# A change to a kernel

A Trainium2 kernel in raw Bass. Each change is traced through the code before it is run; then its result is given, and at the end why.

## The inputs

From the reference program:

~~~python
kernel_name = 'mk_adaln_d2_jaxref_r8_750dd2'
~~~

The reference program's inputs, by name, type and shape:

~~~text
L0_attn_x: float32 [16, 256, 128]
L0_attn_A: float32 [16]
L0_attn_W_b: float32 [16, 128]
L0_attn_b_b: float32 [16]
L0_attn_W_c: float32 [128, 16]
L0_attn_b_c: float32 [128]
L0_attn_D: float32 [128]
L0_attn_W_t: float32 [1, 128]
L0_attn_b_t: float32 [1]
L0_attn_W_o: float32 [128, 128]
L0_attn_b_o: float32 [128]
L0_ffn_gate_weight: float32 [8, 128]
L0_ffn_gate_up_proj: float32 [8, 256, 128]
L0_ffn_down_proj: float32 [8, 128, 128]
L0_ffn_similarity_matrix: float32 [8, 8]
L0_c: float32 [16, 128]
L0_wmod: float32 [128, 768]
L1_attn_w_q: float32 [128, 128]
L1_attn_w_k: float32 [128, 128]
L1_attn_w_v: float32 [128, 128]
L1_attn_w_o: float32 [128, 128]
L1_attn_rel_emb: float32 [65, 8]
L1_ffn_Wr1: float32 [128, 32]
L1_ffn_br1: float32 [32]
L1_ffn_Wr2: float32 [32, 8]
L1_ffn_br2: float32 [8]
L1_ffn_Ws1: float32 [128, 512]
L1_ffn_bs1: float32 [512]
L1_ffn_Ws2: float32 [512, 128]
L1_ffn_bs2: float32 [128]
L1_ffn_We1: float32 [8, 128, 512]
L1_ffn_be1: float32 [8, 512]
L1_ffn_We2: float32 [8, 512, 128]
L1_ffn_be2: float32 [8, 128]
L1_c: float32 [16, 128]
L1_wmod: float32 [128, 768]
~~~

## The kernel

This version passes the check below. Parts that the changes do not touch are left out, as marked.

~~~python
from contextlib import ExitStack
import concourse.bass as bass
from concourse import mybir
F32 = mybir.dt.float32
BF16 = mybir.dt.bfloat16
U32 = mybir.dt.uint32
ALU = mybir.AluOpType
ACT = mybir.ActivationFunctionType
AX = mybir.AxisListType.X
P = 128
B, S, D = 16, 256, 128
TOK = B * S
NT = TOK // P
CH = 512
NC = TOK // CH
TPC = CH // P
N = 16
H, HD = 16, 8
REL = 32
EPS = 1e-5
NEG = -1e18
# ... lines 22 to 25 left out
THRESHOLD = 0.7
RANK_AT = 0
# ... lines 28 to 36 stand in the diff
OB = I1 + I1 + KB1
GT = 256
UT = 4
NG = (2 * TOK + E * (GT - 1)) // GT
FULL = (NG - 1) // UT
# ... lines 42 to 44 left out
def build(nc, A, out):
    ctx = ExitStack()
    with ctx:
        def sb(name, shape, dt=F32):
            return ctx.enter_context(nc.sbuf_tensor("sb_" + name, shape, dt))
        def sem(name):
            return ctx.enter_context(nc.semaphore(name))
        bank = [ctx.enter_context(nc.psum_tensor(f"bank{i}", [P, 512], F32)) for i in range(8)]
# ... lines 53 to 57 left out
        identb = sb("identb", [P, P], BF16)
        ones = sb("ones", [P, P])
# ... lines 60 to 68 left out
        XN = sb("XN", [P, 2, TPC, D])
        epsc = sb("epsc", [P, 1])
        TMP = sb("TMP", [P, 2, CH])
        ARENA = 154 * 1024 // 4
        arena = sb("arena", [P, ARENA])
        class Region:
            def __init__(self, at=0):
                self.at = at
            def take(self, n, dt=F32):
                words = n if dt == F32 else (n + 1) // 2
                v = arena[:, self.at:self.at + words]
                self.at += words
                assert self.at <= ARENA, self.at * 4
                return v if dt == F32 else v.bitcast(BF16)
        R = Region()
# ... lines 84 to 86 left out
        R = Region(dense_base)
# ... lines 88 to 105 left out
        R = Region(dense_base)
# ... lines 107 to 126 left out
        R = Region(moe_base)
# ... lines 128 to 145 left out
        R = Region(moe_units)
# ... lines 147 to 152 left out
        R = Region(dense_base)
# ... lines 154 to 158 left out
        RT_2 = R.take(2 * CH).rearrange("p (s n) -> p s n", s=2)
        QR = R.take(2 * CH).rearrange("p (s n) -> p s n", s=2)
        KR = R.take(2 * CH).rearrange("p (s n) -> p s n", s=2)
        HI = R.take(4 * CH, BF16).rearrange("p (s w n) -> p s w n", s=2, w=2)
        LO = R.take(4 * CH, BF16).rearrange("p (s w n) -> p s w n", s=2, w=2)
# ... lines 164 to 177 stand in the diff
        rel0r = R.take(HD)
        rel0c = R.take(1)
# ... lines 180 to 194 stand in the diff
        CX = R.take(2 * CH).rearrange("p (s n) -> p s n", s=2)
        selp = R.take(NP * P).rearrange("p (c n) -> p c n", c=NP)
        woT1 = R.take(D)
        gD = scratch("gates", [4, B, D])
        qD = scratch("q_parts", [H, 3 * HD, TOK], BF16)
        kD = scratch("k_parts", [H, 3 * HD, TOK], BF16)
        vD = scratch("v_rows", [TOK, H * VW])
        cD = scratch("context", [H * VW, TOK])
        rD = scratch("context_rel", [P, TOK])
# ... lines 204 to 227 left out
        s_y = sem("s_y")
# ... lines 229 to 254 left out
        s_zero = sem("s_zero")
        s_din = sem("s_din")
        s_din7 = sem("s_din7")
# ... lines 258 to 264 stand in the diff
        s_bl = sem("s_bl")
        s_r1 = sem("s_r1")
        s_mx = sem("s_mx")
# ... lines 268 to 270 left out
        s_mr = sem("s_mr")
        s_r2 = sem("s_r2")
        s_ex = sem("s_ex")
        s_pv = sem("s_pv")
        s_pe = sem("s_pe")
        s_rl = sem("s_rl")
        s_re = sem("s_re")
        s_cst = [sem("s_cst0"), sem("s_cst1")]
        s_rst = sem("s_rst")
# ... lines 280 to 316 left out
        def wait(eng, s, v):
            if isinstance(v, int) and v <= 0:
                return
            eng.wait_ge(s, v)
        @block.sync
        def _(sp):
            n = [0]
            def const(dst, src):
                sp.dma_start(dst, src).then_inc(s_const, 16)
                n[0] += 1
            sp.dma_start(cT[:, :, :], A["cT"]).then_inc(s_cw, 16)
            sp.dma_start(wmod[:, :, :], A["wmod"]).then_inc(s_cw, 16)
            for c in range(NC):
                sp.dma_start(X[:, c * TPC:(c + 1) * TPC, :],
                             A["x"][c * CH:(c + 1) * CH, :].rearrange("(t p) d -> p t d", p=P)).then_inc(s_x[c], 16)
# ... lines 332 to 343 left out
            assert n[0] == 12
            half = NG * GT // 8
            for x in range(8):
                sp.dma_start(xsD[x * half:(x + 1) * half, :], A["padding"]).then_inc(s_pad, 16)
            for dst, src in ((relk[:, :, :], A["relk"]), (GTf[0:25, :], A["gt"]), (rel0r[:, :], A["rel0r"]),
# ... lines 349 to 356 stand in the diff
            sp.dma_start(GATE[:, :, :, :].rearrange("p g b f -> p (g b f)"),
                         gD[0:2].rearrange("g b f -> (g b f)").partition_broadcast(P)).then_inc(s_gld, 16)
            sp.wait_ge(s_yr, NC)
            for dst, src in ((gateT[:, :], A["gateT"]), (sim[:, :, :], A["sim"]), (iota[:, :], A["iota"])):
                sp.dma_start(dst, src).then_inc(s_wm[0], 16)
            def w0_load(e, k):
                sp.dma_start(W0[:, k, :], A["w0"][e]).then_inc(s_w[0][k], 16)
# ... lines 364 to 370 left out
            sp.dma_start(GATE[:, :, :, :].rearrange("p g b f -> p (g b f)"),
                         gD[2:4].rearrange("g b f -> (g b f)").partition_broadcast(P)).then_inc(s_gld, 16)
# ... lines 373 to 386 stand in the diff
                sp.wait_ge(s_v, c + 1)
                k = c % 2
                for w, dst, parts in ((0, qD, (HI, HI, LO)), (1, kD, (HI, LO, HI))):
                    for r, src in enumerate(parts):
                        sp.dma_start(dst[:, HD * r:HD * (r + 1), c * CH:(c + 1) * CH], src[:, k, w, :]
                                     ).then_inc(s_qst[k], 16)
                sp.dma_start(vD[c * CH:(c + 1) * CH, :].rearrange("(t p) n -> p t n", p=P),
# ... lines 394 to 411 stand in the diff
                    s, hb = w % 2, w // 2
# ... lines 413 to 440 stand in the diff
            sp.dma_start(DN[0:H * (NP - 1), :], values[:, HD, 0:part].rearrange("h (c t) -> c h t", c=NP - 1)
                         ).then_inc(s_din, 16)
            sp.dma_start(selp[:, :, :], A["selp"]).then_inc(s_wo, 16)
            sp.dma_start(woT1[:, :], A["woT1"]).then_inc(s_wo, 16)
            for k, (lo, hi) in enumerate(((0, 2 * CH), (2 * CH, part))):
                sp.dma_start(C1[:, lo:hi], values[:, 0:HD, lo:hi]).then_inc(s_cin[k], 16)
                sp.dma_start(R1[:, lo:hi], rD[:, lo:hi]).then_inc(s_cin[k], 16)
            store_values(NP - 1)
            for k in range(2):
                sp.wait_ge(s_cst[k], 16 * 8 * NP)
# ... lines 451 to 457 stand in the diff
                sp.dma_start(dst, src).then_inc(s_wm[1], 16)
            for dst, src in ((rowid[:, :, :], A["rowid"]), (steps[:, :, :], A["steps"]), (below[:, :], A["below"])):
                sp.dma_start(dst, src).then_inc(s_wm[1], 16)
            sp.wait_ge(s_yr, 2 * NC)
            sp.dma_start(W1S[:, :], A["w1s"]).then_inc(s_sw, 16)
            def load_tile(j, k):
# ... lines 464 to 466 left out
                sp.dma_start(W1[:, k, :], A["w1"][bass.ds(e, 1)].rearrange("o p n -> p (o n)")).then_inc(s_ew[k], 16)
# ... lines 468 to 481 left out
            for c in range(NC):
                for k in range(2):
                    at = k * TOK + c * CH
                    sp.dma_start(YG[k][:, c * TPC:(c + 1) * TPC, :],
                                 yD[at:at + CH, :].rearrange("(t p) d -> p t d", p=P)).then_inc(s_yl[c], 16)
# ... lines 487 to 492 left out
        def _(pool):
            nc.gpsimd.memset(WBpad[:, 0:112], 0.0)
            nc.gpsimd.memset(WBpad[:, 128:240], 0.0)
# ... lines 496 to 503 stand in the diff
                xs = X[:, c * TPC:(c + 1) * TPC, :].rearrange("p t f -> p (t f)")
                nc.gpsimd.tensor_tensor(xs, xs, TMP[:, c % 2, :], ALU.add).then_inc(s_yr, 1)
            for c in range(NC):
                residual(c, c)
            for c in range(NC):
# ... lines 509 to 517 left out
                nc.gpsimd.tensor_tensor(xs, xs, TMP[:, c % 2, :], ALU.add).then_inc(s_r0, 1)
            for c in range(NC):
                k = c % 2
                pool.wait_ge(s_rot, 5 * c + 2)
                wait(pool, s_lo, 2 * (c - 1))
# ... lines 523 to 565 left out
            for c in range(NC):
                pool.wait_ge(s_yl[c], 32)
                cs = slice(c * TPC, (c + 1) * TPC)
                nc.gpsimd.tensor_tensor(YG[1][:, cs, :], YG[1][:, cs, :],
                                        w2[:, cs].unsqueeze(2).to_broadcast([P, TPC, D]), ALU.mult).then_inc(s_y2, 1)
        @block.scalar
        def _(act):
            act.wait_ge(s_cw, 32)
            nc.scalar.activation(scT[:, :, :], cT[:, :, :], ACT.Silu).then_inc(s_cm, 1)
            def layer_norm(n, then=None):
                l, first = n // 2, 3 * (n % 2)
# ... lines 577 to 600 left out
            def moe0(i, first):
                for j in range(2 * NC):
                    u = i * 2 * NC + j
                    act.wait_ge(s_up[0], u + 1)
                    wait(act, s_hm, u - 1)
# ... lines 606 to 610 left out
            for c in range(NC):
                k = c % 2
                if c >= 2:
                    act.wait_ge(s_qst[k], 16 * 7 * (c // 2))
# ... lines 615 to 652 stand in the diff
                    wait(act, s_m1, c)
                    nc.scalar.activation(RT1[0:32, c % 2, :], bank[3 + c % 2][0:32, :], ACT.Relu, bias=br1[0:32, :]
# ... lines 655 to 665 left out
            for c in range(NC):
                wait(act, s_sdn, c - 1)
# ... lines 668 to 673 left out
            def hidden(j, k):
                wait(act, s_dn[1], j - 1)
# ... lines 676 to 687 left out
            for c in range(NC):
                act.wait_ge(s_yl[c], 32)
                for t in range(TPC):
                    T = c * TPC + t
# ... lines 692 to 694 left out
        def _(dve):
# ... lines 696 to 738 left out
            def normalise(n):
                dve.wait_ge(s_sd, n + 1)
                link(v.reciprocal(RSTD[:, :], SD[:, :]))
                for c in range(NC):
                    wait(dve, s_tr, n * NC + c - 1)
                    for t in range(TPC):
                        T = c * TPC + t
# ... lines 746 to 856 left out
            def accumulate(m, u, j, src):
                c = j % NC
                dve.wait_ge(s_dn[m], u + 1)
                wait(dve, s_acc[m], u - NC + 1 + (NC if m else 0))
                for t in range(TPC):
                    T = c * TPC + t
# ... lines 863 to 866 left out
            def step_weights(m, i, table, e0, n):
                wait(dve, s_acc[m], e0)
                ins = v.tensor_copy(wstep[:, 0:n, :], table)
                ins.then_inc(s_ws[m], 1)
            def moe0(i, last=False):
                step_weights(0, i, WD[:, bass.ds(2 * i, 2), :], i * 2 * NC, 2)
                dve.wait_ge(s_ws[0], i + 1)
                for j in range(2 * NC):
                    u = i * 2 * NC + j
                    dve.wait_ge(s_act[0], u + 1)
                    wait(dve, s_dn[0], u - 1)
# ... lines 878 to 888 left out
                statistics(c)
# ... lines 890 to 896 stand in the diff
            link(v.tensor_tensor(GTf[0:25, :], GTf[0:25, :], GTB[0:25, :], ALU.subtract))
            link(v.tensor_scalar(GTf[0:25, :], GTf[0:25, :], half_mask[0:25, :], None, ALU.mult))
            link(v.tensor_scalar(rel0c[0:25, :], half_mask[0:25, :], -1.0, 1.0, ALU.mult, ALU.add))
            v.scalar_tensor_tensor(out=GTB[0:25, :], in0=GTB[0:25, :], scalar=rel0c[0:25, :], in1=GTf[0:25, :],
# ... lines 901 to 907 left out
            for c in range(NC):
# ... lines 909 to 923 left out
                wait(dve, s_lo, 2 * (c - 1))
# ... lines 925 to 929 left out
                for t in range(TPC):
                    ins = v.tensor_tensor(VT[:, k, t, :].rearrange("p (h v) -> p h v", v=VW)[:, :, 0:HD],
                                          bank[4][:, t * D:(t + 1) * D].rearrange("p (h v) -> p h v", v=HD),
# ... lines 933 to 953 stand in the diff
                dve.wait_ge(s_tm, i + 1)
# ... lines 955 to 978 stand in the diff
                    dve.wait_ge(s_din7, 16)
                    v.reciprocal(DR7[0:H, :], DN7[0:H, :]).then_inc(s_dr, 1)
                if c < NC:
                    dve.wait_ge(s_cr, c + 1)
# ... lines 983 to 988 stand in the diff
                if c >= 2:
# ... lines 990 to 1008 left out
            v.tensor_copy(tot[:, :].unsqueeze(2), IN[:, :, NT - 1:NT]).then_inc(s_tot, 1)
# ... lines 1010 to 1046 left out
            def tile_in(j, k):
                dve.wait_ge(s_xp, j + 1)
                if not isinstance(j, int) or j >= UT:
                    dve.wait_ge(s_yo[k], 32 * (j // UT) if isinstance(j, int) else step[0] * 32 + (32 if k < step[1] else 0))
                v.tensor_copy(rid[:, k, :].unsqueeze(2), XR[:, k, :, D:RW])
                wait(dve, s_up[1], 2 * (j - 1))
                v.tensor_copy(XT[:, k % 2, :], bank[4 + k % 2][:, 0:GT]).then_inc(s_xt, 1)
            def results(j, k):
                dve.wait_ge(s_dn[1], j + 1)
                v.tensor_tensor(YS[:, k, :, :], bank[6 + k % 2][:, 0:GT].rearrange("p (r n) -> p r n", r=2),
                                W1[:, k, OB:OB + D].unsqueeze(1).to_broadcast([P, 2, D]), ALU.add).then_inc(s_ys, 1)
# ... lines 1058 to 1068 left out
            last = FULL * UT
# ... lines 1070 to 1082 left out
        def _(pe):
            mm = nc.tensor.matmul
# ... lines 1085 to 1087 left out
            for l in range(2):
                for m in range(6):
                    at = (l * 6 + m) * B
                    mm(bank[0][:, at:at + B], wmod[:, l, m * D:(m + 1) * D], scT[:, l, :], start=True, stop=True)
            for l in range(2):
                for g, m in ((0, 2), (1, 5)):
                    at = (2 * l + g) * D
# ... lines 1095 to 1111 left out
            mm(bank[5][:, 0:D], ones[0:1, :], crow[0:1, :], start=True, stop=True).then_inc(s_y0, 1)
# ... lines 1113 to 1120 left out
            for c in range(NC):
                pe.wait_ge(s_hs, c // 4 + 1)
                wait(pe, s_gt, c - 1)
                for t in range(TPC):
                    T = c * TPC + t
                    b = T // 2
                    dst = bank[6 + c % 2][:, t * D:(t + 1) * D]
                    at = (T % 2) * P
# ... lines 1129 to 1141 left out
            mm(bank[7][:, 0:E], ones[:, :], cnt[:, :], start=True, stop=True).then_inc(s_cnt, 1)
            def down0(u, j):
                k = (j // NC) % 2
                pe.wait_ge(s_hm, u + 1)
                wait(pe, s_acc[0], u - 1)
# ... lines 1147 to 1150 left out
            def moe0(i):
                for j in range(2 * NC):
# ... lines 1153 to 1156 left out
                    wait(pe, s_hm, u - 1)
# ... lines 1158 to 1168 left out
            for c in range(NC):
                pe.wait_ge(s_hT, 3 * NC)
                for w in range(4):
                    if c:
                        pe.wait_ge(s_rot, 5 * (c - 1) + w + 1)
                    mm(bank[w][:, :], Wqkv[:, w, :], chunk(hT, c), start=True, stop=True).then_inc(s_pj, 1)
                wait(pe, s_v, c)
                for t in range(TPC):
                    T = c * TPC + t
# ... lines 1178 to 1235 stand in the diff
                wait(pe, s_nm, i)
                for g in range(2):
# ... lines 1238 to 1313 stand in the diff
            pe.wait_ge(s_dr, 1)
            for c in range(NC + 1):
                if c < NC:
                    wait(pe, s_cx, c - 1)
                    if c < NC - 1:
                        rows = slice(0, H * (NP - 1))
                        ins = mm(bank[c % 2][:, :], selp[rows, c, :], DR[rows, :], start=True, stop=True)
                    else:
                        pe.wait_ge(s_dr, 2)
                        ins = mm(bank[c % 2][:, :], selp[0:H, 0, :], DR7[0:H, :], start=True, stop=True)
                    ins.then_inc(s_db, 1)
                if c:
# ... lines 1326 to 1331 stand in the diff
                    ins.then_inc(s_y, 1)
            def route(c):
                if 1 <= c <= NC:
                    pe.wait_ge(s_hT, 3 * NC + c)
                    wait(pe, s_relu, c - 2)
# ... lines 1337 to 1340 left out
                if c >= 2:
                    pe.wait_ge(s_relu, c - 1)
                    for t in range(TPC):
                        T = (c - 2) * TPC + t
# ... lines 1345 to 1351 left out
            for c in range(NC):
                if c >= 2:
                    pe.wait_ge(s_rows, 2 * (c - 1))
                for t in range(TPC):
                    T = c * TPC + t
# ... lines 1357 to 1366 left out
            for c in range(NC + 1):
# ... lines 1368 to 1377 left out
                if c:
                    pe.wait_ge(s_sact, c * KB1)
                    wait(pe, s_sout, c - 2)
# ... lines 1381 to 1386 left out
            def transpose_tile(j, k, arrived):
                pe.wait_ge(s_xr[k], arrived)
                wait(pe, s_xt, j - 1)
# ... lines 1390 to 1392 left out
            def up_tile(j, k, arrived):
                pe.wait_ge(s_xt, j + 1)
                pe.wait_ge(s_ew[k], arrived)
                for b in range(KB1):
                    if b % 2 == 0:
                        wait(pe, s_act[1], (j - 2) * KB1 + b + 2)
# ... lines 1399 to 1402 left out
            def down_tile(j, k):
                pe.wait_ge(s_act[1], (j + 1) * KB1)
                wait(pe, s_ys, j - 1)
                for r in range(2):
                    for b in range(KB1):
                        ins = mm(bank[6 + k % 2][:, r * D:(r + 1) * D], HMT[:, k % 2, b, r * P:(r + 1) * P],
                                 W1[:, k, I1 + b * D:I1 + (b + 1) * D], start=(b == 0), stop=(b == KB1 - 1),
                                 skip_group_check=True)
# ... lines 1411 to 1423 left out
            last = FULL * UT
# ... lines 1425 to 1431 left out
def constants():
# ... lines 1433 to 1436 left out
    token = (np.arange(NT)[None, :] * P + np.arange(P)[:, None]).astype(np.float32)
    k["rowid"] = np.stack([token, token + np.float32(TOK)], axis=1)
    count = np.arange(64, dtype=np.float32)
    k["steps"] = np.tile(np.stack([count, count * np.float32(GT)])[None], (P, 1, 1))
    k["padding"] = np.zeros((NG * GT // 8, RW), dtype=np.float32)
# ... lines 1442 to 1448 stand in the diff
        k["selp"][c, :, c] = np.eye(H, dtype=np.float32)[:, :, None]
    k["selp"] = k["selp"].reshape(NP * H, NP, H * HD)
    low = np.zeros((25, 1), np.float32)
# ... lines 1452 to 1524 left out
~~~

## The check

Each version is built for the chip and then run in the instruction-level simulator with its race detector on. The run must end, and the outputs must be finite and agree with the reference within bounds. A version can fail by a data race, a semaphore race, a deadlock, NaN or inf, wrong values, a read of memory that it has not written, or a refusal by the build. The simulator fills memory that was never written with NaN and refuses most reads of bytes that still belong to an earlier tile.

## Change 1, to the kernel above

~~~diff
--- before.py
+++ after.py
@@ -28,9 +28,11 @@
 NP = B // 2
 HS = 2 * H
 X0 = 160
-QB = X0 + P
-RING = 3
-RING2 = 5
+BQ = 2 * REL
+BG = 8
+PQ = S + P
+RING = 5
+BATCH = 3
 VW = HD + 1
 LOWEST = -3e38
 W1W = I1 + I1 + KB1 + D
@@ -164,14 +166,13 @@
         VT = R.take(2 * TPC * H * VW).rearrange("p (s t n) -> p s t n", s=2, t=TPC)
         before_attention = max(R.at, scan_end, moe0_end)
         R = Region(0)
-        BH = R.take(HS * QB, BF16).rearrange("p (h q) -> p h q", h=HS)
-        BL = R.take(HS * QB, BF16).rearrange("p (h q) -> p h q", h=HS)
-        PT1 = R.take(HS * P).rearrange("p (h q) -> p h q", h=HS)
-        PT0 = R.take(HS * S).rearrange("p (h q) -> p h q", h=HS)
-        early = R.at
-        assert early >= before_attention
-        QG = R.take(HS * S, BF16).rearrange("p (h q) -> p h q", h=HS)
-        KG = R.take(HS * S, BF16).rearrange("p (h q) -> p h q", h=HS)
+        BH = R.take(2 * HS * BQ, BF16).rearrange("p (m q) -> p m q", q=BQ)
+        BL = R.take(2 * HS * BQ, BF16).rearrange("p (m q) -> p m q", q=BQ)
+        PT = R.take(HS * PQ).rearrange("p (h q) -> p h q", h=HS)
+        VS = R.take(TPC * H * VW).rearrange("p (t h v) -> p t h v", t=TPC, h=H)
+        early = max(R.at, before_attention)
+        R = Region(early)
+        QG, KG = [[R.take(HS * S, BF16).rearrange("p (h q) -> p h q", h=HS) for _ in range(2)] for _ in range(2)]
         relk = R.take(X0 * HD).rearrange("p (x d) -> p x d", d=HD)
         GTf = R.take(X0 + P)
         GTB = R.take(X0 + P, BF16)
@@ -180,15 +181,13 @@
         MX0 = R.take(HS * 8).rearrange("p (h b) -> p h b", h=HS)
         MX1 = R.take(HS * 4).rearrange("p (h b) -> p h b", h=HS)
         NM = R.take(2 * 32, BF16).rearrange("p (c n) -> p c n", c=2)
-        VS = R.take(TPC * H * VW).rearrange("p (t h v) -> p t h v", t=TPC, h=H)
-        CTS = R.take(2 * CH).rearrange("p (s n) -> p s n", s=2)
-        RS = R.take(HS * 64).rearrange("p (h i) -> p h i", h=HS)
+        CTS = [TMP[:, 0, :], TMP[:, 1, :]] + [XN[:, k, :, :].rearrange("p t d -> p (t d)") for k in range(2)]
+        RS = R.take(2 * HS * REL).rearrange("p (m a) -> p m a", a=REL)
         half_mask = R.take(1)
         attn_end = R.at
-        R = Region(0)
+        R = Region(early)
         C1 = R.take(TOK)
         R1 = R.take(TOK)
-        R = Region(early)
         DN = R.take(CH)
         DR = R.take(CH)
         DN7, DR7 = R.take(CH), R.take(CH)
@@ -258,7 +257,7 @@
         s_cr = sem("s_cr")
         s_tab = sem("s_tab")
         s_tb = sem("s_tb")
-        s_in = sem("s_in")
+        s_in = [sem("s_in0"), sem("s_in1")]
         s_vin = sem("s_vin")
         s_gen = sem("s_gen")
         s_bh = sem("s_bh")
@@ -349,8 +348,9 @@
                              (rel0c[0:25, :], A["rel0c"]), (half_mask[0:25, :], A["lowrows"])):
                 sp.dma_start(dst, src).then_inc(s_tab, 16)
             sp.wait_ge(s_zero, 1)
-            sp.dma_start(QG[24:25, :, :], A["onesrow"]).then_inc(s_tab, 16)
-            sp.dma_start(KG[25:26, :, :], A["onesrow"]).then_inc(s_tab, 16)
+            for k in range(2):
+                sp.dma_start(QG[k][24:32, :, :], A["qrows"]).then_inc(s_tab, 16)
+                sp.dma_start(KG[k][24:32, :, :], A["krows"]).then_inc(s_tab, 16)
             sp.wait_ge(s_gg, 1)
             sp.dma_start(gD.rearrange("g b f -> b g f"), GG[:, :, :]).then_inc(s_gst, 16)
             sp.wait_ge(s_gst, 16)
@@ -373,14 +373,12 @@
             for dst, src in ((Wqkv[:, :, :], A["wqkv"]), (ropes[:, :, :], A["ropes"]), (rel0[:, :], A["rel0"]),
                              (relv[:, :], A["rel0r"])):
                 sp.dma_start(dst, src).then_inc(s_wp, 16)
-            def load_pair(i, first):
+            def load_pair(i, k):
                 at = i * CH
-                if not first:
-                    sp.wait_ge(s_r2, i * 24)
-                for dst, src in ((QG, qD), (KG, kD)):
+                for dst, src in ((QG[k], qD), (KG[k], kD)):
                     sp.dma_start(dst[0:3 * HD, :, :].rearrange("p (h s) q -> p h (s q)", h=H),
-                                 src[:, :, bass.ds(at, CH)].rearrange("h r t -> r h t")).then_inc(s_in, 16)
-                sp.dma_start(QG[25:26, :, :], A["zerorow"]).then_inc(s_in, 16)
+                                 src[:, :, bass.ds(at, CH)].rearrange("h r t -> r h t")).then_inc(s_in[k], 16)
+                sp.dma_start(QG[k][25:26, :, :], A["zerorow"]).then_inc(s_in[k], 16)
             for c in range(NC):
                 sp.wait_ge(s_hi, 2 * (c + 1))
                 sp.wait_ge(s_lo, 2 * (c + 1))
@@ -394,18 +392,17 @@
                              VT[:, k, :, :]).then_inc(s_qst[k], 16)
                 if c == 1:
                     sp.wait_ge(s_qst[0], 16 * 7)
-                    load_pair(0, True)
+                    load_pair(0, 0)
             for k in range(2):
                 sp.wait_ge(s_qst[k], 16 * 7 * NC // 2)
-            def load_values(i, first):
-                if not first:
-                    sp.wait_ge(s_pv, i * 4)
+            def load_values(i):
+                wait(sp, s_pv, i * 4)
                 sp.dma_start(VS[:, :, :, :].rearrange("p t h v -> p t (h v)"),
                              vD[bass.ds(i * CH, CH), :].rearrange("(t p) n -> p t n", p=P)).then_inc(s_vin, 16)
-            def move_maxima(i):
+            def move_maxima(i, k):
                 sp.wait_ge(s_nm, i + 1)
                 for g in range(2):
-                    sp.dma_start(QG[25:26, g * H:(g + 1) * H, :].rearrange("o h q -> o (h q)"),
+                    sp.dma_start(QG[k][25:26, g * H:(g + 1) * H, :].rearrange("o h q -> o (h q)"),
                                  NM[:, g, :]).then_inc(s_mr, 16)
             def store_values(i):
                 for w in range(4):
@@ -413,28 +410,37 @@
                     sp.wait_ge(s_pe, i * 4 + w + 1)
                     at = i * CH + s * S
                     for j in range(4):
-                        src = CTS[32 * j:32 * j + VW, w % 2, :].rearrange("v (g q) -> v g q", g=2)
+                        src = CTS[w][32 * j:32 * j + VW, :].rearrange("v (g q) -> v g q", g=2)
                         sp.dma_start(
                             cD.rearrange("(g j v) t -> j v g t", g=4, j=4)[j, :, 2 * hb:2 * hb + 2, bass.ds(at, S)],
                             src).then_inc(s_cst[w % 2], 16)
             def store_relative(i):
                 sp.wait_ge(s_re, i * 4 + 4)
                 for s in range(2):
-                    for j in range(4):
-                        sp.dma_start(
-                            rD.rearrange("(h d) t -> d h t", h=H)[:, :, bass.ds(i * CH + s * S + 64 * j, 64)],
-                            RS[32 * j:32 * j + HD, :, :].rearrange("d (h s) i -> d h s i", s=2)[:, :, s, :]
-                        ).then_inc(s_rst, 16)
-            load_values(0, True)
-            move_maxima(0)
-            with sp.Fori(1, NP) as i:
-                load_pair(i, False)
+                    for t in (1, 0):
+                        for j in range(4):
+                            at = i * CH + s * S + t * P + 32 * j
+                            sp.dma_start(
+                                rD.rearrange("(h d) t -> d h t", h=H)[:, :, bass.ds(at, REL)],
+                                RS[32 * j:32 * j + HD, :, :].rearrange("d (h s t) a -> d h s t a", s=2, t=2)
+                                [:, :, s, t, :]).then_inc(s_rst, 16)
+            def pair_moves(i, k, last=False):
+                if not last:
+                    sp.wait_ge(s_r2, i * 24)
+                    load_pair(i + 1, 1 - k)
+                move_maxima(i, k)
+                store_relative(i - 1)
                 store_values(i - 1)
-                load_values(i, False)
-                move_maxima(i)
-                store_relative(i - 1)
+                load_values(i)
+            load_values(0)
+            load_pair(1, 1)
+            move_maxima(0, 0)
+            with sp.Fori(1, NP - 2, 2) as i:
+                pair_moves(i, 1)
+                pair_moves(i + 1, 0)
+            pair_moves(NP - 1, 1, last=True)
             sp.wait_ge(s_r2, 24 * NP)
-            for s, k in ((s_cst[0], 16 * 8), (s_cst[1], 16 * 8), (s_rst, 16 * 8)):
+            for s, k in ((s_cst[0], 16 * 8), (s_cst[1], 16 * 8), (s_rst, 16 * 16)):
                 sp.wait_ge(s, k * (NP - 1))
             part = (NP - 1) * CH
             values = cD.rearrange("(h v) t -> h v t", v=VW)
@@ -451,7 +457,7 @@
             sp.dma_start(DN7[0:H, :], values[:, HD, part:TOK]).then_inc(s_din7, 16)
             sp.dma_start(chunk(C1, NP - 1), values[:, 0:HD, part:TOK]).then_inc(s_cin[2], 16)
             store_relative(NP - 1)
-            sp.wait_ge(s_rst, 16 * 8 * NP)
+            sp.wait_ge(s_rst, 16 * 16 * NP)
             sp.dma_start(chunk(R1, NP - 1), chunk(rD, NP - 1)).then_inc(s_cin[2], 16)
             for dst, src in ((Wr1[:, :], A["wr1"]), (Wr2[0:33, :], A["wr2"]), (br1[0:32, :], A["br1"]),
                              (iota[:, :], A["iota"])):
@@ -496,8 +502,10 @@
             nc.gpsimd.memset(WTpad[:, 0:112], 0.0)
             nc.gpsimd.memset(WTpad[:, 128:240], 0.0)
             nc.gpsimd.memset(ones[:, :], 1.0).then_inc(s_set, 1)
-            nc.gpsimd.memset(QG[:, :, :].bitcast(F32), 0.0)
-            nc.gpsimd.memset(KG[:, :, :].bitcast(F32), 0.0).then_inc(s_zero, 1)
+            nc.gpsimd.memset(QG[0][:, :, :].bitcast(F32), 0.0)
+            nc.gpsimd.memset(KG[0][:, :, :].bitcast(F32), 0.0)
+            nc.gpsimd.memset(QG[1][:, :, :].bitcast(F32), 0.0)
+            nc.gpsimd.memset(KG[1][:, :, :].bitcast(F32), 0.0).then_inc(s_zero, 1)
             nc.gpsimd.memset(ACC[:, :, :], 0.0).then_inc(s_zero, 1)
             def residual(c, u):
                 pool.wait_ge(s_gt, u + 1)
@@ -615,38 +623,39 @@
                 for w, src in ((0, QR), (1, KR)):
                     act.wait_ge(s_rot, 5 * c + 5) if w else act.wait_ge(s_qr, c + 1)
                     nc.scalar.copy(HI[:, k, w, :], src[:, k, :]).then_inc(s_hi, 1)
-            def bias_high(i, banks=range(18)):
-                if not isinstance(i, int) and banks[0] == 0:
-                    act.wait_ge(s_r2, i * 24)
-                for g in banks:
-                    act.wait_ge(s_gen, i * 18 + g + 1)
-                    at = g * 16
-                    nc.scalar.copy(BH[:, :, at:at + 16].rearrange("p h q -> p q h"),
-                                   bank[g % RING][:, :].rearrange("p (q h) -> p q h", h=HS)).then_inc(s_bh, 1)
+            def bias_high(i):
+                for g in range(BG):
+                    act.wait_ge(s_gen, i * BG + g + 1)
+                    nc.scalar.copy(BH[:, :, 8 * g:8 * g + 8],
+                                   bank[g % RING][:, :].rearrange("p (m x) -> p m x", x=8)).then_inc(s_bh, 1)
+            def relative_out(i):
+                for w in range(4):
+                    act.wait_ge(s_rl, i * 4 + w + 1)
+                    if w == 0:
+                        wait(act, s_rst, i * 16 * 16)
+                    nc.scalar.copy(RS[:, :, 8 * w:8 * w + 8],
+                                   bank[5 + w % 2][:, :].rearrange("p (m x) -> p m x", x=8)).then_inc(s_re, 1)
+            def values_out(i):
+                for w in range(4):
+                    act.wait_ge(s_pv, i * 4 + w + 1)
+                    wait(act, s_cst[w % 2], 16 * 8 * i)
+                    nc.scalar.copy(CTS[w], bank[4 - w % 2][:, :]).then_inc(s_pe, 1)
             def exponentials(i):
                 for r in range(24):
                     act.wait_ge(s_r2, i * 24 + r + 1)
-                    dst = PT0[:, 2 * r:2 * r + 2, :] if r < 16 else PT1[:, 4 * (r - 16):4 * (r - 16) + 4, :]
+                    dst = PT[:, 2 * r:2 * r + 2, 0:S] if r < 16 else PT[:, 4 * (r - 16):4 * (r - 16) + 4, S:PQ]
                     q = S if r < 16 else P
-                    nc.scalar.activation(dst, bank[r % RING2][:, :].rearrange("p (h q) -> p h q", q=q),
+                    nc.scalar.activation(dst, bank[r % RING][:, :].rearrange("p (h q) -> p h q", q=q),
                                          ACT.Exp).then_inc(s_ex, 1)
-            def values_out(i, units=range(4)):
-                for w in units:
-                    act.wait_ge(s_pv, i * 4 + w + 1)
-                    v = 16 * 4 * (2 * i + w // 2)
-                    wait(act, s_cst[w % 2], v)
-                    nc.scalar.copy(CTS[:, w % 2, :], bank[4 - w % 2][:, :]).then_inc(s_pe, 1)
             bias_high(0)
             exponentials(0)
             with act.Fori(1, NP) as i:
-                values_out(i - 1, (0, 1))
-                bias_high(i, range(0, 8))
-                values_out(i - 1, (2,))
-                bias_high(i, range(8, 14))
-                values_out(i - 1, (3,))
-                bias_high(i, range(14, 18))
+                bias_high(i)
+                relative_out(i - 1)
+                values_out(i - 1)
                 exponentials(i)
             values_out(NP - 1)
+            relative_out(NP - 1)
             def relu(c):
                 if c >= 0:
                     act.wait_ge(s_rh, c + 1)
@@ -890,7 +899,7 @@
             dve.wait_ge(s_zero, 2)
             moe0(0)
             link(v.memset(GTB[:, :], 0.0))
-            dve.wait_ge(s_tab, 16 * 7)
+            dve.wait_ge(s_tab, 16 * 9)
             v.tensor_tensor(relk[:, :, :], relk[:, :, :], rel0r[:, :].unsqueeze(1).to_broadcast([P, X0, HD]), ALU.subtract)
             link(v.tensor_scalar(GTf[0:25, :], GTf[0:25, :], rel0c[0:25, :], None, ALU.subtract))
             link(v.tensor_copy(GTB[0:25, :], GTf[0:25, :]))
@@ -933,21 +942,18 @@
                                           relv[:, :].unsqueeze(1).to_broadcast([P, H, HD]), ALU.add)
                 ins.then_inc(s_v, 1)
             def bias_low(i):
-                for g in range(18):
-                    dve.wait_ge(s_bh, i * 18 + g + 1)
-                    at = g * 16
-                    v.tensor_tensor(BL[:, :, at:at + 16].rearrange("p h q -> p q h"),
-                                    bank[g % RING][:, :].rearrange("p (q h) -> p q h", h=HS),
-                                    BH[:, :, at:at + 16].rearrange("p h q -> p q h"), ALU.subtract).then_inc(s_bl, 1)
-            def maxima(i, relative=False):
+                for g in range(BG):
+                    dve.wait_ge(s_bh, i * BG + g + 1)
+                    at = slice(8 * g, 8 * g + 8)
+                    v.tensor_tensor(BL[:, :, at], bank[g % RING][:, :].rearrange("p (m x) -> p m x", x=8),
+                                    BH[:, :, at], ALU.subtract).then_inc(s_bl, 1)
+            def maxima(i):
                 for r in range(24):
                     dve.wait_ge(s_r1, i * 24 + r + 1)
                     dst = MX0[:, 2 * r:2 * r + 2, :] if r < 16 else MX1[:, 4 * (r - 16):4 * (r - 16) + 4, :]
                     v.tensor_reduce(dst.rearrange("p h b -> p (h b)"),
                                     bank[r % RING][:, :].rearrange("p (b c) -> p b c", c=32), AX, ALU.max,
                                     apply_transpose=True).then_inc(s_mx, 1)
-                    if relative and r in (2, 13):
-                        relative_out(i - 1, (r // 8,))
                 dve.wait_ge(s_mx, (i + 1) * 24)
                 v.tensor_tensor(MX0[:, :, 4:8], MX0[:, :, 4:8], MX1[:, :, :], ALU.max).then_inc(s_mc, 1)
             def row_maxima(i):
@@ -955,24 +961,15 @@
                 wait(dve, s_mr, i * 32)
                 v.tensor_reduce(NM[:, :, :], bank[7][:, 0:2 * P].rearrange("p (h g c) -> p h c g", h=2, g=4),
                                 AX, ALU.max, negate=True).then_inc(s_nm, 1)
-            def relative_out(i, units=range(4)):
-                for w in units:
-                    dve.wait_ge(s_rl, i * 4 + w + 1)
-                    if w == 0:
-                        wait(dve, s_rst, i * 16 * 8)
-                    v.tensor_copy(RS[:, :, 16 * w:16 * w + 16].rearrange("p h i -> p i h"),
-                                  bank[5 + w % 2][:, :].rearrange("p (i h) -> p i h", h=HS)).then_inc(s_re, 1)
             bias_low(0)
             maxima(0)
             row_maxima(0)
             with dve.Fori(1, NP) as i:
                 bias_low(i)
-                maxima(i, relative=True)
+                maxima(i)
                 row_maxima(i)
-                relative_out(i - 1, (2, 3))
             dve.wait_ge(s_din, 16)
             v.reciprocal(DR[0:H * (NP - 1), :], DN[0:H * (NP - 1), :]).then_inc(s_dr, 1)
-            relative_out(NP - 1)
             dve.wait_ge(s_gld, 32)
             for c in range(NC + 1):
                 if c == NC - 3:
@@ -983,6 +980,9 @@
                     dve.wait_ge(s_db, c + 1)
                     wait(dve, s_y, NC + c - 1)
                     v.tensor_tensor(CX[:, c % 2, :], chunk(C1, c), bank[c % 2][:, :], ALU.mult).then_inc(s_cx, 1)
+                if c == 1:
+                    for k in range(2):
+                        dve.wait_ge(s_cst[k], 16 * 8 * NP)
                 if c:
                     dve.wait_ge(s_y, NC + c)
                     gated(c - 1, bank[6 + (c - 1) % 2][:, :].rearrange("p (b t f) -> p b t f", b=2, t=2), 0, NC)
@@ -1178,58 +1178,67 @@
                     ins = mm(bank[4][:, t * D:(t + 1) * D], hT[:, T * P:(T + 1) * P], Wqkv[:, 4, :],
                              start=True, stop=True)
                 ins.then_inc(s_pj, 1)
-            def relative_scores(i, banks):
-                for g in banks:
-                    if g < RING:
-                        if not isinstance(i, int):
-                            pe.wait_ge(s_ex, (i - 1) * 24 + 21 + g + 1)
+            def relative_scores(i, k):
+                for g in range(BG):
+                    if g < 3:
+                        if not isinstance(i, int) or i:
+                            pe.wait_ge(s_ex, (i - 1) * 24 + 21 + g)
+                    elif g < RING:
+                        if not isinstance(i, int) or i:
+                            pe.wait_ge(s_ex, i * 24 if g == 3 else i * 24 - 4)
                     else:
-                        pe.wait_ge(s_bl, i * 18 + g - RING + 1)
-                    for x in range(16):
-                        q = g * 16 + x
-                        local = q if q < X0 else q - X0
-                        col = q if q < X0 else q - X0 + P
-                        ins = mm(bank[g % RING][:, x * HS:(x + 1) * HS], GTB[:, X0 - local:X0 - local + P],
-                                 QG[:, :, col], start=True, stop=True)
+                        pe.wait_ge(s_bl, i * BG + g - RING + 1)
+                    out = bank[g % RING][:, :].rearrange("p (m x) -> p m x", x=8)
+                    for x in range(8):
+                        kind, q = g // 4, g % 4 * 8 + x
+                        for b in range(4):
+                            at = 32 * (b + kind) + q
+                            if at < P:
+                                queries = QG[k][:, :, :].rearrange("p h (t q) -> p h t q", q=P)[:, :, :, at]
+                            else:
+                                queries = QG[k][:, :, at].unsqueeze(2).to_broadcast([P, HS, 2])
+                            first = X0 - 32 * kind - q
+                            ins = mm(out[32 * b:32 * b + 32, :, x], GTB[:, first:first + 32], queries,
+                                     start=True, stop=True, skip_group_check=True)
                     ins.then_inc(s_gen, 1)
-            def scores(i, rnd, banks=range(24)):
-                done = s_r1 if rnd == 1 else s_r2
-                ring = RING if rnd == 1 else RING2
+            def scores(i, rnd, k, banks):
                 for r in banks:
-                    if r < RING:
-                        if rnd == 1:
-                            pe.wait_ge(s_bl, i * 18 + 15 + r + 1)
+                    if rnd == 1:
+                        if r < RING:
+                            pe.wait_ge(s_bl, i * BG + (RING + r if r < 3 else r) + 1)
                         else:
-                            pe.wait_ge(s_mx, i * 24 + 21 + r + 1)
-                    elif r < ring:
+                            pe.wait_ge(s_mx, i * 24 + r - RING + 1)
+                    elif r in (3, 4):
                         wait(pe, s_pe, 4 * i)
-                    else:
-                        pe.wait_ge(s_mx if rnd == 1 else s_ex, i * 24 + r - ring + 1)
-                    if r == 0 and rnd == 1:
-                        pe.wait_ge(s_bl, i * 18 + 18)
-                    dst = bank[r % ring]
+                    elif r >= RING:
+                        pe.wait_ge(s_ex, i * 24 + r - RING + 1)
+                    dst = bank[r % RING]
                     if r < 16:
-                        d3 = dst[:, :].rearrange("p (h q) -> p h q", q=S)
                         for x in range(2):
                             h = 2 * r + x
-                            mm(d3[:, x, :], KG[:, h, 0:P], QG[:, h, :], start=(x == 0), stop=False,
+                            mm(dst[:, x * S:(x + 1) * S], KG[k][:, h, 0:P], QG[k][:, h, :], start=(x == 0), stop=False,
                                skip_group_check=True)
-                        ins = mm(d3[:, :, 0:X0], identb[:, :], BH[:, 2 * r:2 * r + 2, 0:X0], start=False,
-                                 stop=rnd == 1, skip_group_check=True)
-                        if rnd == 2:
-                            ins = mm(d3[:, :, 0:X0], identb[:, :], BL[:, 2 * r:2 * r + 2, 0:X0], start=False,
-                                     stop=True, skip_group_check=True)
                     else:
                         h0 = 4 * (r - 16)
                         for x in range(4):
-                            mm(dst[:, x * P:(x + 1) * P], KG[:, h0 + x, P:S], QG[:, h0 + x, P:S], start=(x == 0),
-                               stop=False, skip_group_check=True)
-                        d4 = dst[:, :].rearrange("p (h q) -> p h q", q=P)
-                        ins = mm(d4, identb[:, :], BH[:, h0:h0 + 4, X0:QB], start=False, stop=rnd == 1,
-                                 skip_group_check=True)
-                        if rnd == 2:
-                            ins = mm(d4, identb[:, :], BL[:, h0:h0 + 4, X0:QB], start=False, stop=True,
-                                     skip_group_check=True)
+                            mm(dst[:, x * P:(x + 1) * P], KG[k][:, h0 + x, P:S], QG[k][:, h0 + x, P:S],
+                               start=(x == 0), stop=False, skip_group_check=True)
+                pe.wait_ge(s_bh if rnd == 1 else s_bl, (i + 1) * BG)
+                for r in banks:
+                    add_bias(r, BH, rnd == 1, s_r1)
+                    if rnd == 2:
+                        add_bias(r, BL, True, s_r2)
+            def add_bias(r, part, last, done):
+                t = 0 if r < 16 else 1
+                n, q = (2, S) if t == 0 else (4, P)
+                h0 = 2 * r if t == 0 else 4 * (r - 16)
+                dst = bank[r % RING][:, :].rearrange("p (h q) -> p h q", q=q)
+                src = part[:, :, :].rearrange("p (h t) q -> p h t q", t=2)[:, h0:h0 + n, t, :]
+                for b in range(4):
+                    w = min(BQ, q - 32 * b)
+                    ins = mm(dst[32 * b:32 * b + 32, :, 32 * b:32 * b + w], identb[:, 32 * b:32 * b + 32],
+                             src[:, :, 0:w], start=False, stop=last, skip_group_check=True)
+                if last:
                     ins.then_inc(done, 1)
             def transpose_maxima(i):
                 pe.wait_ge(s_mc, i + 1)
@@ -1238,76 +1247,77 @@
                     ins = nc.tensor.transpose(bank[7][:, g * P:(g + 1) * P],
                                               MX0[:, g * H:(g + 1) * H, :].rearrange("p h b -> p (h b)"), ident[:, :])
                 ins.then_inc(s_tm, 1)
-            def weighted_values(i, halves=range(8)):
+            def weighted_values(i, halves=range(8), after=None):
                 if halves[0] == 0:
                     pe.wait_ge(s_vin, (i + 1) * 16)
+                    pe.wait_ge(s_ex, (i + 1) * 24)
                 for half in halves:
                     w, g = half // 2, half % 2
                     s, hb = w % 2, w // 2
-                    if half in (0, 2):
-                        pe.wait_ge(s_ex, i * 24 + (20 if half == 0 else 24))
                     if g == 0:
                         pe.wait_ge(s_pe, i * 4 + w - 1 if w >= 2 else i * 4)
+                        if after is not None and w < 2:
+                            pe.wait_ge(s_mx, after * 24 + (24 if w else 20))
                     for j in range(4):
                         h = 4 * (2 * hb + g) + j
                         mm(bank[4 - w % 2][32 * j:32 * j + VW, g * S:(g + 1) * S], VS[:, 2 * s, h, :],
-                           PT0[:, 2 * h + s, :], start=True, stop=False, skip_group_check=True)
+                           PT[:, 2 * h + s, 0:S], start=True, stop=False, skip_group_check=True)
                     for j in range(4):
                         h = 4 * (2 * hb + g) + j
                         ins = mm(bank[4 - w % 2][32 * j:32 * j + VW, g * S + P:(g + 1) * S],
-                                 VS[:, 2 * s + 1, h, :], PT1[:, 2 * h + s, :], start=False, stop=True,
+                                 VS[:, 2 * s + 1, h, :], PT[:, 2 * h + s, S:PQ], start=False, stop=True,
                                  skip_group_check=True)
                     if g:
                         ins.then_inc(s_pv, 1)
             def weighted_relative(i, parts=range(8)):
+                both = PT[:, :, :].rearrange("p h (t q) -> p h t q", q=P)[:, :, 0:3:2, :]
+                if parts[0] == 0:
+                    pe.wait_ge(s_ex, (i + 1) * 24)
                 for part in parts:
                     w = part // 2
                     if part % 2 == 0:
                         pe.wait_ge(s_re, i * 4 + w - 1 if w >= 2 else i * 4)
-                    for x in range(8 * (part % 2), 8 * (part % 2) + 8):
-                        a = 16 * w + x
+                    out = bank[5 + w % 2][:, :].rearrange("p (h t x) -> p h t x", t=2, x=8)
+                    for x in range(4 * (part % 2), 4 * (part % 2) + 4):
+                        a = 8 * w + x
                         for j in range(4):
-                            q = 64 * j + a
-                            dst = bank[5 + w % 2][32 * j:32 * j + HD, x * HS:(x + 1) * HS]
-                            if q < P:
-                                ins = mm(dst, relk[:, q, :], PT0[:, :, q], start=True, stop=True,
+                            q = 32 * j + a
+                            rows = out[32 * j:32 * j + HD, :, :, x]
+                            ins = mm(rows, relk[:, q, :], both[:, :, :, q], start=True, stop=q >= REL - 1,
+                                     skip_group_check=True)
+                            if q < REL - 1:
+                                ins = mm(rows[:, :, 1], relk[:, P + q, :], PT[:, :, P + q], start=False, stop=True,
                                          skip_group_check=True)
-                            else:
-                                near = q < P + REL - 1
-                                ins = mm(dst, relk[:, q - P, :], PT1[:, :, q - P], start=True, stop=not near,
-                                         skip_group_check=True)
-                                if near:
-                                    ins = mm(dst, relk[:, q, :], PT0[:, :, q], start=False, stop=True,
-                                             skip_group_check=True)
                     if part % 2:
                         ins.then_inc(s_rl, 1)
-            pe.wait_ge(s_tab, 16 * 7)
+            def pair(i, k):
+                pe.wait_ge(s_in[k], (i + 2 - k) * 24)
+                relative_scores(i, k)
+                for part in range(8):
+                    weighted_relative(i - 1, (part,))
+                    scores(i, 1, k, range(BATCH * part, BATCH * part + BATCH))
+                weighted_values(i - 1, range(3), after=i)
+                transpose_maxima(i)
+                weighted_values(i - 1, range(3, 8), after=i)
+                pe.wait_ge(s_mr, (i + 1) * 32)
+                for part in range(8):
+                    scores(i, 2, k, range(BATCH * part, BATCH * part + BATCH))
+            pe.wait_ge(s_tab, 16 * 9)
             pe.wait_ge(s_tb, 1)
             pe.wait_ge(s_rot, 5 * NC)
             pe.wait_ge(s_v, NC)
-            pe.wait_ge(s_in, 16 * 3)
-            relative_scores(0, range(18))
-            scores(0, 1)
+            pe.wait_ge(s_in[0], 16 * 3)
+            relative_scores(0, 0)
+            for part in range(8):
+                scores(0, 1, 0, range(BATCH * part, BATCH * part + BATCH))
             transpose_maxima(0)
             pe.wait_ge(s_mr, 32)
-            scores(0, 2)
-            with pe.Fori(1, NP) as i:
-                weighted_values(i - 1, range(4))
-                pe.wait_ge(s_in, (i + 1) * 16 * 3)
-                for half, banks in ((4, (0, 4)), (5, (4, 7)), (6, (7, 10)), (7, (10, 13))):
-                    relative_scores(i, range(*banks))
-                    weighted_values(i - 1, (half,))
-                relative_scores(i, range(13, 16))
-                weighted_relative(i - 1, (0,))
-                relative_scores(i, range(16, 18))
-                weighted_relative(i - 1, (1,))
-                for part in range(2, 6):
-                    scores(i, 1, range(6 * part - 12, 6 * part - 6))
-                    weighted_relative(i - 1, (part,))
-                transpose_maxima(i)
-                weighted_relative(i - 1, (6, 7))
-                pe.wait_ge(s_mr, (i + 1) * 32)
-                scores(i, 2)
+            for part in range(8):
+                scores(0, 2, 0, range(BATCH * part, BATCH * part + BATCH))
+            with pe.Fori(1, NP - 2, 2) as i:
+                pair(i, 1)
+                pair(i + 1, 0)
+            pair(NP - 1, 1)
             weighted_values(NP - 1)
             weighted_relative(NP - 1)
             pe.wait_ge(s_wo, 32)
@@ -1326,6 +1336,8 @@
                     k = (c - 1) % 2
                     pe.wait_ge(s_cx, c)
                     wait(pe, s_gt, NC + c - 2)
+                    if c == 1:
+                        pe.wait_ge(s_re, 4 * NP)
                     for t in range(TPC):
                         ins = mm(bank[6 + k][:, t * D:(t + 1) * D], CX[:, k, t * P:(t + 1) * P], woT1[:, :],
                                  start=True, stop=True)
@@ -1442,7 +1454,13 @@
     k["padding"][:, D] = 2 * TOK + np.arange(NG * GT // 8)
     k["blockmask"] = np.repeat(np.eye(8, dtype=np.float32), N, axis=0)
     k["iota"] = np.tile(np.arange(E, dtype=np.float32), (P, 1))
-    k["onesrow"] = np.ones((1, HS, S), dtype=np.uint16) * np.uint16(0x3F80)
+    rows = np.zeros((2, 8, HS, 8, 32), dtype=np.float32)
+    rows[0, 0] = rows[1, 1] = 1
+    for r, m in enumerate((0, 1, 2, 4, 5, 6)):
+        rows[0, 2 + r, :, m] = 1
+        rows[1, 2 + r, :, m + 1:4 if m < 4 else 8] = NEG
+    rows = (rows.view(np.uint32) >> np.uint32(16)).astype(np.uint16).reshape(2, 8, HS, S)
+    k["qrows"], k["krows"] = rows
     k["zerorow"] = np.zeros((1, HS, S), dtype=np.uint16)
     k["selp"] = np.zeros((NP, H, NP, H, HD), dtype=np.float32)
     for c in range(NP):
~~~

### Trace

1. The hunks in order.
- Constants: `BQ`=64, `BG`=8, `PQ`=384, `RING`=5, `BATCH`=3.
- Arena: banded `BH`/`BL`, merged `PT`, `VS` moved low, two `QG`/`KG` buffers, `CTS` in `TMP` and `XN`, new `RS`, `C1`/`R1` moved to `early`.
- Semaphores: `s_in` becomes two.
- SP: `qrows`/`krows`, `load_pair(i, k)`, `pair_moves`, 16 stores per pair on `s_rst`.
- Pool: four memsets.
- ACT: 8 bias banks, takes over `relative_out`.
- DVE: `s_tab` 144, 8 `bias_low` trips, new `s_cst` wait.
- PE: banded bias, batched scores, `pair`, new `s_re` wait.
- Constants: mask rows.

2. Space. `BH` and `BL` take 2048 words each, `PT` 32*384=12288, `VS` 576: 16960. Past `early`: 4*4096 + 1280 + 288 + 144 + 9 + 256 + 128 + 32 + 2048 + 1 = 20570. With `early`=16960 that is 37530 of 39424. `before_attention` rests on left-out lines; it may reach 18854. The old assert allowed up to 21504. The total cannot be closed from print.

3. Do the moved low buffers hit live data? `load_values(0)` writes `VS` at words 16384 to 16960. It is issued after both `s_qst[k]` waits, hence after every `s_hi`, `s_lo` and `s_v`, so the projection operands are finished. `PT` is written after `s_r2`, behind `s_mr`, which SP issues later still. `BH`/`BL` cover 0 to 4096, a subset of what was written at that time before.

4. `C1`, `R1` now lie on `QG[0]` and `QG[1]`; `DN` to `selp` fill `KG[0]` exactly (2048+1024+1024), and `woT1` starts `KG[1]`. All those loads follow `sp.wait_ge(s_r2, 24 * NP)`, the last reads of queries and keys. Whether later weight loads such as `Wr1` meet the new 12416-word range is decided by left-out regions.

5. Table rows. `s_tab` gets 5 + 4 DMAs = 144, matching both waits. `qrows` writes row 25 and so does `zerorow` in `load_pair(0, 0)`. Are they ordered? DVE waits for `s_tab` 144 before its loop that raises `s_v`, and SP waits for `s_v` 2 before that load. Ordered.

6. Query buffers. A load gives 48 to `s_in[k]`. PE waits `(i + 2 - k) * 24`: i=1,k=1 gives 48; i=2,k=0 gives 96 (pairs 0, 2); i=7,k=1 gives 192 (pairs 1, 3, 5, 7). Right. `pair_moves(i, k)` loads i+1 into `1 - k` after `s_r2 >= 24i`, the end of pair i-1 in that buffer. `Fori(1, NP - 2, 2)` gives 1, 3, 5, so pairs 1 to 6, then 7 apart.

7. Banks in `relative_scores`. Round 2 leaves r=20,21,22,23,19 in banks 0 to 4. Waits: g=0 on 24(i-1)+21, g=1 on +22, g=2 on +23, g=3 on 24i, g=4 on 24i-4 (r=19 read). g=5,6,7 wait for `s_bl` counts 1,2,3. Exact. At i=0 the `s_rot` and `s_v` waits cover banks 0 to 4.

8. Round 1. r=0,1,2 wait for `s_bl` 6,7,8 (g=5,6,7 in those banks); r=3,4 for 4,5. r=5 waits for `s_mx` 1. The batch wait `s_bh` needs only scores already issued. Round 2, r=0 to 2 have no wait of their own: `s_mr` follows `s_nm`, which follows all 24 maxima, so the reads of banks 0 to 2 are over. r=3,4 wait for `s_pe` 4i. Within a batch r=3p+2 needs exp of 3p-3, issued one batch earlier, so no cycle.

9. `weighted_values(i - 1, after=i)`: bank 4 last holds r=19, wait 20; bank 3 holds r=23, wait 24. w=2,3 wait for `s_pe` of w=0,1. `weighted_relative` uses banks 5 and 6 with `s_re` 4(i-1), then +1, +2. ACT drains relative then values; PE has issued the relative parts before most values, and neither awaits the reverse. At the end ACT drains values first, as PE issues them first.

10. Can `BH` be overwritten while read? The old `s_r2` wait is gone, but ACT's `exponentials(i-1)` waited for all 24 `s_r2`, and PE matmuls complete in program order. DVE's `BL` write waits for `s_bh`, raised by ACT after that. Both hold. `PT` is rewritten after `s_r2`, issued behind all uses of pair i-1.

11. `CTS`: `s_cst[w%2]` gains 128 per pair; ACT waits 128i before w=0, and w=2 finds it met already, with nothing of pair i counted towards it. `TMP` is next written in `gated(0)`, after DVE waits 128*NP; `XN` later still. `RS`: 2*2*4=16 DMAs, 256 per pair, matching ACT and SP.

12. Bias values. Column 8g+x is 32*kind+q for query 32(b+kind)+q. The old table column was X0-query+key; the new `first + p'` = X0-32kind-q+p' is equal. Query 32b+64 and key 32b+31 are 33 apart, outside `REL`, where the table less its far value is zero. For b=3, kind=1 the query is 128+q, broadcast to both halves; `add_bias` with t=1 uses w=32 there and skips it. The identity slice picks keys 32b to 32b+31.

13. Masks for queries below the block. Query block m has 1 in row 26+r, and key blocks m+1 to 3 (or 7) have NEG. Blocks 3 and 7 need none. Half 0 keys stay clear for queries of half 1. `GTB` is zero below row 25, so the new rows add nothing to the bias. Q row 24 meets K row 24 = 0; K row 25 = 1 carries the maximum.

14. PSUM bits. The relative start matmul clears its quadrant, then only q<31 (j=0) adds at once to the t=1 columns; earlier columns keep their data. In scores, x=0 starts the bank and later x overwrites cleared bits; the bias pieces then accumulate on set bits. `both` takes t=0 and t=2 of `PT`, the two diagonal blocks, and `relk[:, P + q, :]` serves the near block. The store puts t*128+32j+a back at the right token.

15. Operand forms. `out[32 * b:32 * b + 32, :, x]` is [32,64] against queries [128,32,2]: 64 columns each. Whether the builder wants equal shapes is not in print. Outputs start at 0/32/64/96 and M is 32, which the Trainium skill's TensorE page on matmul tiling allows; column tiles may share a bank.

16. Tail. Bank 6 is reused at c=1 after `s_re` 4*NP; banks 0 and 1 after `s_ex` 24*NP. SP's last relative store depends on ACT, which needs `s_rst` 1792, already issued. No cycle.

17. No fault is found in the printed lines. The riskiest access is round 2's unguarded write of banks 0 to 2, closed by `pe.wait_ge(s_mr, (i + 1) * 32)`. What remains is the unseen space and region layout and the [32,64] shape. The forecast is a pass.

Verdict before the run: it passes the check (chance of passing: 77 in 100).

### Result

The version passed the check. It also gave the right result on a Trainium2 chip.

## Why change 1 passed

A near version failed with a data race:

~~~text
RaceCondition: Single-core race (core 0)
WRITE(sb_TMP) without proper synchronization with prior op READ(sb_TMP) that updates s_cst0 to 912, but this WRITE only waited on s_cst0 >= 896. The prior op is SDMA packets on HWDGE queue of SP (qSPDynamicHW) engines 0,1,2,3,4,5,6,7,8 (#392 on engine 0).
Prior Instruction I-673 :  SP DMACopy wait:S[s_pe]>=29 out=[dt.float32@context_set+3584:[[4096, 9], [147456, 2], [1, 256]]] in=[dt.float32@sb_TMP_set:[[1024, 9], [256, 2], [1, 256]]] queue=qSPDynamicHW mode=Copy oob_is_err=True cce_op=AluOpType.bypass single_packet=False ant_dge_precooked=True  update:S[s_cst0]+=16
[cut]
~~~

From that version to this one:

~~~diff
--- before.py
+++ after.py
@@ -981,4 +981,7 @@
                     wait(dve, s_y, NC + c - 1)
                     v.tensor_tensor(CX[:, c % 2, :], chunk(C1, c), bank[c % 2][:, :], ALU.mult).then_inc(s_cx, 1)
+                if c == 1:
+                    for k in range(2):
+                        dve.wait_ge(s_cst[k], 16 * 8 * NP)
                 if c:
                     dve.wait_ge(s_y, NC + c)
~~~

The weakest place is the new home of `CTS[0]` and `CTS[1]`, the two slots of `TMP`. In the kernel before the change `CTS` was an arena region of its own, so no gate update could touch it.

SP stores the last pair's slots after `s_pe`. The `gated` call, whose body is left out, likely writes `TMP` at c == 1. SP's earlier waits cover only `k * (NP - 1)` = 128 * 7 = 896, and DVE inherits that through the loads it awaits.

The near version lacks `dve.wait_ge(s_cst[k], 16 * 8 * NP)`. Its message shows that gap: the DMA waits for `s_pe` >= 29, which is 4*7 + 0 + 1, so pair 7, w = 0. It takes `s_cst0` to 912, while the `TMP` write had waited only for 896. The writer is not named; `gated(0)` is likely. With the wait at 1024, all 64 stores on each semaphore have completed before the write.

The rule: a DMA's source is free once its full completion count is awaited; a lower count of that semaphore does not show it. The DMA page states the completion part, and the message enforces it. The remaining orders hold as traced: two `s_in` counts, bank waits after `RING` = 5, `s_mr` before round 2, and 256 on `s_rst` per pair.

The trace in hindsight. Step 11 decided it: it put `TMP` after DVE's wait for 128*NP, exactly what the near version lacks. Step 17 named the banks of round 2 as riskiest instead; they hold too. Step 9 understates the order in "PE has issued the relative parts before most values": in `pair` all eight parts come before any value of the same pair. The other numbers recount correctly, among them 16960, 20570, 12416 and 1792. Steps 2 and 4 left the space and region overlap open, step 15 the [32,64] output shape; the pass settles these for this build. Step 11 on `gated(0)` and `XN` rested on left-out lines.

To carry over. When a staging buffer that DMAs read is moved onto a buffer with another later writer, check that this writer waits for the completion count of the last store, not of the one before the last iteration.
